# A change to a kernel

A Trainium2 kernel in raw Bass. Each change is traced through the code before it is run; then its result is given, and at the end why.

## The inputs

From the reference program:

~~~python
kernel_name = 'mk_flamingo_gated_d4_seqx_r8_c030b7'
~~~

The reference program's inputs, by name, type and shape:

~~~text
x: float32 [4, 256, 256]
ctx_512: float32 [4, 256, 64]
g_xattn: float32 [4]
g_ffn: float32 [4]
L0_xattn_W_k: float32 [64, 64]
L0_xattn_b_k: float32 [64]
L0_xattn_ln_gamma: float32 [256]
L0_xattn_ln_beta: float32 [256]
L0_ffn_gate_w: float32 [256, 8]
L0_ffn_gate_b: float32 [8]
L0_ffn_expert_w: float32 [8, 256, 256]
L0_ffn_expert_b: float32 [8, 256]
L1_xattn_Wq: float32 [256, 256]
L1_xattn_Wkv_expand: float32 [512, 64]
L1_xattn_Wout: float32 [256, 256]
L1_ffn_w_gate: float32 [1024, 256]
L1_ffn_w_up: float32 [1024, 256]
L1_ffn_w_down: float32 [256, 1024]
L2_xattn_Wq: float32 [64, 64]
L2_xattn_Wk: float32 [64, 64]
L2_xattn_gamma_raw: float32 []
L2_ffn_w12: float32 [8, 256, 256]
L2_ffn_w3: float32 [8, 256, 128]
L2_ffn_router_w: float32 [8, 256]
L2_ffn_expert_bias: float32 [8]
L2_ffn_sw1: float32 [1024, 256]
L2_ffn_sw2: float32 [1024, 256]
L2_ffn_sw3: float32 [256, 1024]
L3_ffn_W_router: float32 [8, 256]
L3_ffn_W_sgate: float32 [1, 256]
L3_ffn_Ws_gate_up: float32 [256, 1408]
L3_ffn_Ws_down: float32 [704, 256]
L3_ffn_We_gate_up: float32 [8, 256, 352]
L3_ffn_We_down: float32 [8, 176, 256]
~~~

## The kernel

This version passes the check below. Parts that the changes do not touch are left out, as marked.

~~~python
from contextlib import ExitStack
import concourse.bass as bass
from concourse import mybir
F32 = mybir.dt.float32
BF16 = mybir.dt.bfloat16
U32 = mybir.dt.uint32
ALU = mybir.AluOpType
ACT = mybir.ActivationFunctionType
X = mybir.AxisListType.X
P = 128
B, S, D, C = 4, 256, 256, 64
T = S // P
DC = D // P
W = T * D
E = 8
H_FFN = 1024
HC = H_FFN // P
# ... lines 18 to 20 left out
NH1, HD1 = 16, 16
NH3, KV3, HD3 = 32, 8, 8
K1 = 6 * HD1
K3 = 6 * HD3
G1 = 4
M1, M3 = G1 * (HD1 + 1), KV3 * (HD3 + 1)
TOPK_ROW = max(1, int(S * 0.3))
ROUNDS = -(-TOPK_ROW // 8)
TURNS = B // 2
# ... lines 30 to 36 left out
class Signal:
    def __init__(self, sem, per=1, credit=0):
        self.sem, self.per, self.credit = sem, per, credit
    def count(self, n, k=None):
        return n * self.per + (self.per if k is None else k) + self.credit
# ... lines 42 to 70 left out
def flamingo_gated(nc, x, ctx_512, g_xattn, g_ffn, W_k0, b_k0, ln_gamma, ln_beta, gate_w, gate_b, expert_w, expert_b,
                   Wq1, Wkv1, Wout1, w_gate, w_up, w_down, Wq2, Wk2, gamma_raw, w12, w3, router_w, expert_bias,
                   sw1, sw2, sw3, W_router, W_sgate, Ws_gate_up, Ws_down, We_gate_up, We_down, consts, out):
    with ExitStack() as ctx:
# ... lines 75 to 79 left out
        xs = sb("xs", [P, B, W])
        adj = sb("adj", [P, B, T * S])
        ctx_all = sb("ctx_all", [P, B, T * C])
# ... lines 83 to 91 left out
        bk_row, bk_col = small.take(C), small.take(1, parts=C)
# ... lines 93 to 95 left out
        raw64 = small.take(3 * C, parts=C)
        wT64 = small.take(3 * C, parts=C)
        wk0T, wq2T, wk2T = (wT64[:, k * C:(k + 1) * C] for k in range(3))
# ... lines 99 to 107 left out
        wq1T, wout1T, wkv1T = sp0.take(DC * D), sp0.take(DC * D), sp0.take(2 * D, parts=C)
# ... lines 109 to 117 left out
        raw_wq1, raw_wkv1, raw_wout1 = sp2.take(W), sp2.take(4 * C), sp2.take(W)
# ... lines 119 to 123 left out
        shared = sb("shared", [P, 6912])
# ... lines 125 to 140 left out
        xn, xnT, cx, ctxT = carve((W,), (W,), (T * C,), (S, F32, C))
        base = (W + W + T * C + S,)
        _, kv0, kvT0, oT0, z0, e0 = carve(base, (T * C,), (S, F32, C), (S, F32, C), (T * S,), (T * S,))
        _, acc0, qkT, sim, work, th, aa = carve(base, (W,), (2 * S, F32, C), (T * S,), (T * S,), (T * S,), (T * S,))
        rexp = [shared[:, t * 2048:(t + 1) * 2048] for t in range(T)]
        _, qT1, kT1, nmax1, sh1, shT1, rec1 = carve(base, (NH1 * S, BF16), (NH1 * S, BF16), (T * NH1,),
                                                    (T * 2 * NH1, BF16), (S, BF16, 2 * NH1), (T * NH1,))
        sph = Space(shared)
        qs1 = [sph.take(T * NH1 * K1, BF16) for _ in range(2)]
        ks1 = [sph.take(T * NH1 * (K1 + 2), BF16) for _ in range(2)]
        rest1 = [late[:, k * W:(k + 1) * W] for k in range(2)]
        sp1 = Space(late, 2 * W + 4 * C)
        vpad1 = [sp1.take(T * NH1 * M1) for _ in range(2)]
# ... lines 154 to 188 left out
        normed = {l: k * B for k, l in enumerate(("l0x", "l0f", "l1x", "l1f", "l2f", "l3x", "l3f"))}
        xn_ready = sig("xn_ready")
        cx_ready = {l: sig(f"{l}_cx_ready") for l in ("l0x", "l0f", "l1x", "l3x")}
        l0_z_ready, l0_e_ready = sig("l0_z_ready"), sig("l0_e_ready")
        l0_pick_ready, rexp_free = sig("l0_pick_ready"), sig("rexp_free", T, 2)
        aa_ready, sim1_ready = sig("aa_ready"), sig("sim1_ready")
        q1_ready, k1_ready = ({l: sig(f"{l}_{n}") for l in ("l1x", "l3x")}
                              for n in ("q1_ready", "k1_ready"))
        qparts_ready, kparts_ready = ({l: sig(f"{l}_{n}") for l in ("l1x", "l3x")}
                                      for n in ("qparts_ready", "kparts_ready"))
        vpad_ready, pads_ready = sem("vpad_ready"), sem("pads_ready")
        shift_ready = {l: sig(f"{l}_shift_ready") for l in ("l1x", "l3x")}
        shift_in = {"l1x": sig("l1x_shift_in", 32), "l3x": sig("l3x_shift_in", 64)}
        v_ready = sig("l3x_v_ready")
        pv_done = {"l1x": sig("l1x_pv_done", NH1 // 2, 2), "l3x": sig("l3x_pv_done", NH3 // 2, 2)}
        xq_ready, y_ready = sig("xq_ready"), sig("y_ready", T)
        yq_ready = sig("yq_ready", T)
        sg2_ready, sg3_ready = sig("sg2_ready", HC + T * E // 2), sig("sg3_ready", SC3 + T * E)
        lg3_ready, sc3_ready = sig("lg3_ready"), sig("sc3_ready")
        x_done = sig("x_done")
        with_credit = (rexp_free, pv_done["l1x"], pv_done["l3x"])
        counts, drains, loop_start = {g: 0 for g in "ABCV"}, [1] * 8, {}
        def plan(loop, turns, **groups):
            loop_start[loop] = list(drains)
            made = {}
            for g, (firsts, wide, keys) in groups.items():
                made[g] = Fills(filled.get(g), counts[g], [psum[:, k * BANK:(k + wide) * BANK] for k in firsts],
                                [bank_drained[k] for k in firsts], [drains[k] for k in firsts], keys, turns)
                counts[g] += turns * len(keys)
                for j in range(len(keys)):
                    drains[firsts[j % len(firsts)]] += turns
            return made
        def streams(*stages):
            return [(k[0], s, *k[1:]) for stage in stages for s in range(2) for k in stage]
        pl = {}
        pl["prep0"] = plan("prep0", 1, A=([0, 1, 2], 1, [("w64",), ("xT", 0), ("xT", 1)]))
        pl["l0x"] = plan("l0x", TURNS, A=([0, 1, 2, 3, 4], 1, streams([("cT",)], [("kv",)], [("oT",)], [("sim",)], [("xT",)])))
        pl["l0f"] = plan("l0f", TURNS,
                         A=([6, 7], 1, streams([("gate",)], [("xT",)])),
                         B=([0, 1, 2, 3], 1, streams([("ex", t, k) for t in range(T) for k in range(E // 2)])),
                         C=([4, 5], 1, streams([("cT",)], [("qk",)], [("sim",)]) + [("AT", 0), ("AT", 1)]))
        pl["prep1"] = plan("prep1", 1, A=([0, 1, 2, 3], 1, [("wq",), ("wkv",), ("wout",)]))
        pl["l1x"] = plan("l1x", TURNS,
                         A=([4, 5], 1, streams([("cT",)],
                                               [("qsT", k) for k in range(4)] + [("ksT", k) for k in range(4)]
                                               + [("max", k) for k in range(12)] + [("shT",)])
                            + [("tok", 0, 0), ("tok", 0, 1), ("oT", 0), ("out", 0), ("AT", 0), ("AT", 1), ("xT", 0),
                               ("xT", 1), ("tok", 1, 0), ("tok", 1, 1), ("oT", 1), ("out", 1)]),
                         B=([0, 2], 2, streams([("q",), ("kv",)], [("sc", k) for k in range(NH1 // 2)])),
                         V=([6], 2, streams([("pv",)])))
        pl["prep1b"] = plan("prep1b", 1, A=([0, 1, 2, 3], 1, [("tern", w, k) for w in range(3) for k in range(2)]))
        pl["prep2a"] = plan("prep2a", 1, A=([0, 1, 2, 3], 1, [("sw", w, k) for w in range(3) for k in range(4)]))
        pl["l1f"] = plan("l1f", TURNS,
                         A=([6, 7], 1, streams([("qT",)], [("xT",)], [("yT", 0), ("yT", 1)], [("dn",)])),
                         B=([0, 1, 2, 3], 1, streams([(w, t, h) for t in range(T) for h in range(2) for w in "gu"])),
                         C=([4, 5], 1, streams([("hT", t, h) for t in range(T) for h in range(2)],
                                               [("had", t, h) for t in range(T) for h in range(2)])))
        pl["prep2b"] = plan("prep2b", 1, A=([0, 1, 2, 3], 1, [("w12", k) for k in range(8)] + [("w3", k) for k in range(4)]
                                           + [("r",)]))
        pl["l2f"] = plan("l2f", TURNS,
                         A=([6, 7], 1, streams([("gate",)]) + [("hrT", 0, t, k) for t in range(T) for k in range(2)]
                            + [("dn", 0), ("xT", 0), ("xT", 1)] + [("hrT", 1, t, k) for t in range(T) for k in range(2)]
                            + [("dn", 1)]),
                         B=([0, 1, 2, 3], 1, streams([("sh", j) for j in range(HC)]
                                                     + [("ro", t, k) for t in range(T) for k in range(E // 2)])))
        pl["l3x"] = plan("l3x", TURNS,
                         A=([4, 5], 1, streams([("qsT", k) for k in range(4)] + [("ksT", k) for k in range(2)]
                                               + [("max", k) for k in range(32)] + [("shT",)])),
                         B=([0, 2], 2, [("sc", 0, k) for k in range(NH3 // 2)] + [("tok", 0)] + [("sc", 1, k) for k in range(2)]
                            + [("xT", 0), ("xT", 1)] + [("sc", 1, k) for k in range(2, NH3 // 2)] + [("tok", 1)]),
                         V=([6], 2, streams([("pv",)])))
        pl["l3f"] = plan("l3f", TURNS,
                         A=([6, 7], 1, streams([("gate",)]) + [("hrT", 0, t, k) for t in range(T) for k in range(3)]
                            + [("dnS", 0), ("dnR", 0), ("xT", 0), ("xT", 1)]
                            + [("hrT", 1, t, k) for t in range(T) for k in range(3)] + [("dnS", 1), ("dnR", 1)]),
                         B=([0, 1, 2, 3], 1, streams([("sh", j) for j in range(SC3)]
                                                     + [("ro", t, k) for t in range(T) for k in range(E)])))
        def q3d(v, *dims):
            names = "abcd"[:len(dims)]
            return v.rearrange(f"p ({' '.join(names)}) -> p {' '.join(names)}", **dict(zip(names, dims)))
# ... lines 269 to 273 left out
        def _(sp):
# ... lines 275 to 279 left out
            for k, w in enumerate((W_k0, Wq2, Wk2)):
                load(raw64[:, k * C:(k + 1) * C], w, "cols")
# ... lines 282 to 295 left out
            load(q3d(raw_wkv1, 4, C), Wkv1.rearrange("(o p) i -> p o i", p=P), "l1a")
# ... lines 297 to 305 left out
            sp.wait_ge(pl["l0f"]["B"].filled, pl["l0f"]["B"].full(TURNS - 1, ("ex", 1, T - 1, E // 2 - 1)))
            load(q3d(raw_sw[2], T, H_FFN), sw3.rearrange("(o p) i -> p o i", p=P), "sw3")
            f = pl["l1x"]["A"]
            with sp.Fori(0, TURNS) as i:
                for s in range(2):
                    sp.wait_ge(f.drained(("shT", s)), f.read(i, ("shT", s)))
                    for r in range(2):
                        sp.dma_start(qT1[s][K1 + r:K1 + r + 1, :], shT1[s][r * NH1:(r + 1) * NH1, :])\
                          .then_inc(shift_in["l1x"].sem, 16)
# ... lines 315 to 339 left out
            with sp.Fori(0, TURNS) as i:
                for s in range(2):
                    n = 2 * i + s
                    sp.wait_ge(x_done.sem, x_done.count(n))
                    sp.dma_start(out_v[n], q3d(xs[:, n, :], T, D)).then_inc(stored, 16)
            sp.wait_ge(stored, 16 * B)
        @block.gpsimd
        def _(pool):
# ... lines 348 to 372 left out
            for s in range(2):
                v = vpad1[s].rearrange("p (n x) -> p n x", x=G1 * M1)
                for k in range(G1):
                    at = k * (M1 + HD1 + 1) + HD1
                    pool.memset(v[:, :, at:at + 1], 1.0)
            pool.wait_ge(rexp_free.sem, rexp_free.count(B - 1))
            for s in range(2):
                pool.memset(ks1[s].rearrange("p (h k) -> p h k", k=K1 + 2)[:, :, K1:], 1.0)
            pool.drain().then_inc(vpad_ready, 1)
            with pool.Fori(0, TURNS) as i:
                for s in range(2):
                    for t in range(T):
                        rows = slice(t * H_FFN, (t + 1) * H_FFN)
                        pool.wait_ge(y_ready.sem, y_ready.count(2 * i + s, t + 1))
# ... lines 387 to 394 left out
            for s in range(2):
                pool.memset(vpad3[s], 0.0)
                pool.memset(qs3[s].rearrange("p (h k) -> p h k", k=64)[:, :, K3:], 0.0)
                kv = ks3[s].rearrange("p (h k) -> p h k", k=64)
                pool.memset(kv[:, :, K3:K3 + 2], 1.0)
                pool.memset(kv[:, :, K3 + 2:], 0.0)
# ... lines 401 to 405 left out
            with pool.Fori(0, TURNS) as i:
                for s in range(2):
                    n = 2 * i + s
                    pool.wait_ge(cx_ready["l3x"].sem, cx_ready["l3x"].count(n))
                    own_instruction(pool)
                    for t in range(T):
                        pool.tensor_copy(diagonal3(s, t)[:, :, 0:HD3],
                                         cx[s][:, t * C:(t + 1) * C].rearrange("p (j k) -> p j k", k=HD3))
                    pool.drain().then_inc(v_ready.sem, 1)
        @block.tensor
        def _(pe):
# ... lines 417 to 432 left out
            def turn_next(loop, i, group="A"):
                for s in range(2):
                    pe.wait_ge(xn_ready.sem, xn_ready.count(normed[loop] + 2 * i + 2 + s))
# ... lines 436 to 439 left out
            def turn_cx(f, i, s):
                turn(f, i, ("cT", s), [(C, t * P, cx[s][:, t * C:(t + 1) * C]) for t in range(T)], ident)
# ... lines 442 to 444 left out
            turn(pl["prep0"]["A"], 0, ("w64",), [(C, k * C, raw64[:, k * C:(k + 1) * C]) for k in range(3)], ident)
            for s in range(2):
                pe.wait_ge(xn_ready.sem, xn_ready.count(s))
                turn_x(pl["prep0"]["A"], 0, s, ("xT", s), xn[s])
            next_turned(pl["prep0"]["A"], 0)
            def turn_adjacency(f, i, n, a):
                pe.wait_ge(aa_ready.sem, aa_ready.count(n))
# ... lines 452 to 455 left out
            with pe.Fori(0, TURNS) as i:
                for s in range(2):
                    pe.wait_ge(cx_ready["l0x"].sem, cx_ready["l0x"].count(2 * i + s))
                    turn_cx(f, i, s)
                for s in range(2):
                    pe.wait_ge(f.drained(("cT", s)), f.read(i, ("cT", s)))
                    pe.wait_ge(f.drained(("kv", s)), f.empty(i, ("kv", s)))
                    v = f.slot(("kv", s))
                    for t in range(T):
                        pe.matmul(v[:, t * C:(t + 1) * C], ctxT[s][:, t * P:(t + 1) * P], wk0T, start=True, stop=True)
                    pe.matmul(v[0:C, S:2 * S], wk0T, ctxT[s], start=True, stop=True).then_inc(f.filled, 1)
                for s in range(2):
                    pe.wait_ge(f.drained(("kv", s)), f.read(i, ("kv", s)))
                    pe.wait_ge(f.drained(("oT", s)), f.empty(i, ("oT", s)))
                    v = f.slot(("oT", s))
                    for t in range(T):
                        mm = pe.matmul(v[0:C, 0:S], kv0[s][:, t * C:(t + 1) * C], xnT[s][:, t * S:(t + 1) * S],
# ... lines 473 to 487 left out
            with pe.Fori(0, TURNS) as i:
                for s in range(2):
                    pe.wait_ge(cx_ready["l0f"].sem, cx_ready["l0f"].count(2 * i + s))
                    turn_cx(fc, i, s)
# ... lines 492 to 499 left out
                for s in range(2):
                    pe.wait_ge(fc.drained(("cT", s)), fc.read(i, ("cT", s)))
# ... lines 502 to 504 left out
                    pe.matmul(v[0:C, 0:S], wq2T, ctxT[s], start=True, stop=True)
                    pe.matmul(v[0:C, S:2 * S], wk2T, ctxT[s], start=True, stop=True).then_inc(fc.filled, 1)
# ... lines 507 to 532 left out
            for key, raw in ((("wq",), raw_wq1), (("wout",), raw_wout1)):
                if key == ("wout",):
                    turn(f, 0, ("wkv",), [(C, o * P, raw_wkv1[:, o * C:(o + 1) * C]) for o in range(4)], ident)
                turn_x(f, 0, 0, key, raw)
            def attention(layer, i, turn_columns, score_max, n_max, nshift, sh, score_exp, values, n_exp, token_blocks,
                          first_results=None):
                fm, fe = pl[layer]["A"], pl[layer]["B"]
                def shift(s):
                    pe.wait_ge(shift_ready[layer].sem, shift_ready[layer].count(2 * i + s))
# ... lines 542 to 548 left out
                def exponentials(s, between):
                    pe.wait_ge(shift_in[layer].sem, shift_in[layer].count(2 * i + s))
                    for m in range(n_exp + 1):
# ... lines 552 to 561 left out
                        else:
                            pe.wait_ge(fe.drained(("sc", s, m - 1)), fe.read(i, ("sc", s, m - 1)))
# ... lines 564 to 572 left out
                rest = list(range(head, n_max))
                cut = [len(rest) * m // (n_exp + 1) for m in range(n_exp + 2)]
                exponentials(0, [rest[cut[m]:cut[m + 1]] for m in range(n_exp + 1)])
# ... lines 576 to 580 left out
            banks_free("l1x")
            fa, fb = pl["l1x"]["A"], pl["l1x"]["B"]
            def turn_columns1(i, s):
                for name, ready, stack, pitch in (("qsT", qparts_ready, qs1, K1), ("ksT", kparts_ready, ks1, K1 + 2)):
                    pe.wait_ge(ready["l1x"].sem, ready["l1x"].count(2 * i + s))
                    for k in range(4):
                        turn(fa, i, (name, s, k), [(pitch, j * S + t * P, stack[s][:, (t * NH1 + 4 * k + j) * pitch:
                                                                                   (t * NH1 + 4 * k + j + 1) * pitch])
# ... lines 589 to 591 left out
            def max1(i, s, k):
# ... lines 593 to 595 left out
                for j, h in enumerate(heads):
                    pe.matmul(v[:, j * nk:(j + 1) * nk], qT1[s][0:K1, h * S + t * P:h * S + (t + 1) * P],
                              kT1[s][0:K1, h * S:h * S + nk], start=True, stop=True)
# ... lines 599 to 601 left out
            def exp1(i, s, m):
                pe.wait_ge(fb.drained(("sc", s, m)), fb.empty(i, ("sc", s, m)))
                v = fb.slot(("sc", s, m))
                for j in range(2):
                    h, o = 2 * m + j, j * BANK
                    for t, at, nq in ((0, o, S), (1, o + S, P)):
                        pe.matmul(v[:, at:at + nq], kT1[s][0:K1 + 2, h * S + t * P:h * S + (t + 1) * P],
                                  qT1[s][0:K1 + 2, h * S + t * P:(h + 1) * S], start=True, stop=True)
                        mm = pe.matmul(v[:, at:at + P], identb, mask_k, start=False, stop=True, skip_group_check=True)
                mm.then_inc(fb.filled, 1)
            def values1(s, m):
                pv, p = pl["l1x"]["V"].slot(("pv", s)), pexp1[m % 2]
                for j in range(2):
                    h, o = 2 * m + j, j * (S + P)
                    g, first, last = h // G1, h % G1 == 0, h % G1 == G1 - 1
                    pe.matmul(pv[0:M1, g * S:(g + 1) * S], vpad1[s][:, h * M1:(h + 1) * M1], p[:, o:o + S],
                              start=first, stop=last)
                    mm = pe.matmul(pv[0:M1, g * S + P:(g + 1) * S], vpad1[s][:, (NH1 + h) * M1:(NH1 + h + 1) * M1],
                                   p[:, o + S:o + S + P], start=False, stop=last, skip_group_check=True)
                return mm
            def token_blocks1(s, t):
                return [(P, g * M1, oT13[s][0:M1, g * S + t * P:g * S + (t + 1) * P]) for g in range(NH1 // G1)]
            def turn_heads(i, s):
                pe.wait_ge(fa.drained(("tok", s, 1)), fa.read(i, ("tok", s, 1)))
                turn_x(fa, i, s, ("oT", s), rest1[s])
            def project(i, s):
                pe.wait_ge(fa.drained(("oT", s)), fa.read(i, ("oT", s)))
                pe.wait_ge(fa.drained(("out", s)), fa.empty(i, ("out", s)))
                v = fa.slot(("out", s))
                for t in range(T):
                    for c in range(DC):
                        mm = pe.matmul(v[:, t * D:(t + 1) * D], xoT1[s][:, c * S + t * P:c * S + (t + 1) * P],
                                       wout1T[:, c * D:(c + 1) * D], start=(c == 0), stop=(c == DC - 1))
                mm.then_inc(fa.filled, 1)
            def first_results(i, m):
                if m == 4:
                    turn_heads(i, 0)
                elif m == 6:
# ... lines 640 to 648 stand in the diff
                        for c in range(DC):
# ... lines 650 to 655 stand in the diff
                    for t in range(T):
                        mm = pe.matmul(v[:, t * BANK:(t + 1) * BANK], ctxT[s][:, t * P:(t + 1) * P], wkv1T,
                                       start=True, stop=True)
                    mm.then_inc(fb.filled, 1)
                attention("l1x", i, turn_columns1, max1, 12, 2 * NH1, sh1, exp1, values1, NH1 // 2, token_blocks1, first_results)
                turn_heads(i, 1)
                project(i, 1)
                next_turned(fa, i)
            banks_free("prep1b")
            f = pl["prep1b"]["A"]
            pe.wait_ge(tern_ready, 1)
            for w in range(2):
                for c in range(DC):
                    turn(f, 0, ("tern", w, c), [(P, o * P, tern[w][:, o * D + c * P:o * D + (c + 1) * P])
                                                for o in range(HC)], identb, BF16)
            for k in range(2):
                turn(f, 0, ("tern", 2, k), [(P, (c % 4) * D + o * P, tern[2][:, o * H_FFN + c * P:o * H_FFN + (c + 1) * P])
                                            for c in range(4 * k, 4 * k + 4) for o in range(T)], identb, BF16)
            f = pl["prep2a"]["A"]
            pe.wait_ge(ld["sw12"], 16 * 2)
            for w in range(2):
                for k in range(4):
                    c, half = k // 2, k % 2
                    turn(f, 0, ("sw", w, k), [(P, j * P, raw_sw[w][:, (4 * half + j) * D + c * P:(4 * half + j) * D + (c + 1) * P])
                                              for j in range(4)], ident)
            pe.wait_ge(ld["sw3"], 16)
            for k in range(4):
                turn(f, 0, ("sw", 2, k), [(P, j * D + o * P, raw_sw[2][:, o * H_FFN + (2 * k + j) * P:o * H_FFN + (2 * k + j + 1) * P])
# ... lines 684 to 686 left out
            with pe.Fori(0, TURNS) as i:
                for s in range(2):
                    pe.wait_ge(xq_ready.sem, xq_ready.count(2 * i + s))
# ... lines 690 to 719 left out
                for s in range(2):
                    for t in range(T):
                        pe.wait_ge(yq_ready.sem, yq_ready.count(2 * i + s, t + 1))
# ... lines 723 to 764 left out
            fa, fb = pl["l2f"]["A"], pl["l2f"]["B"]
# ... lines 766 to 809 left out
            fa, fb = pl["l3x"]["A"], pl["l3x"]["B"]
            def turn_queries3(i, s, fills):
                pe.wait_ge(qparts_ready["l3x"].sem, qparts_ready["l3x"].count(2 * i + s))
# ... lines 813 to 815 left out
            def turn_keys3(i, s):
                pe.wait_ge(kparts_ready["l3x"].sem, kparts_ready["l3x"].count(2 * i + s))
# ... lines 818 to 823 left out
            def shift3(i, s):
                pe.wait_ge(shift_ready["l3x"].sem, shift_ready["l3x"].count(2 * i + s))
# ... lines 826 to 836 left out
            def exp3(i, s, m):
                pe.wait_ge(fb.drained(("sc", s, m)), fb.empty(i, ("sc", s, m)))
                v = fb.slot(("sc", s, m))
# ... lines 840 to 856 left out
            def exponentials3(i, s, between):
                fv, n_exp = pl["l3x"]["V"], NH3 // 2
                pe.wait_ge(shift_in["l3x"].sem, shift_in["l3x"].count(2 * i + s))
                for m in range(n_exp + 1):
# ... lines 861 to 863 left out
                    if m == 0:
                        pe.wait_ge(fv.drained(("pv", s)), fv.empty(i, ("pv", s)))
                        pe.wait_ge(v_ready.sem, v_ready.count(2 * i + s))
                    else:
                        pe.wait_ge(fb.drained(("sc", s, m - 1)), fb.read(i, ("sc", s, m - 1)))
# ... lines 869 to 885 left out
            def batches3(i, last):
                def second(m, at):
                    prefix3(i, 1, m, at)
                def following(m, at):
                    if m == 1 and at == 0:
                        turn_next("l3x", i, "B")
# ... lines 892 to 909 left out
            fa, fb = pl["l3f"]["A"], pl["l3f"]["B"]
# ... lines 911 to 959 left out
        def _(act):
            def move(f, i, key, dst, view, scale=1.0):
                act.wait_ge(f.filled, f.full(i, key))
                v = f.slot(key)
                act.activation(dst, view(v), ACT.Copy, scale=scale).then_inc(f.drained(key), 1)
# ... lines 965 to 969 left out
            move(pl["prep0"]["A"], 0, ("w64",), wT64, lambda v: v[0:C, 0:3 * C])
            act.wait_ge(const_ready, 1)
            def move_next(f, i):
                for s in range(2):
                    move(f, i, ("xT", s), xnT[s], lambda v: v[:, 0:W])
            move_next(pl["prep0"]["A"], 0)
            f = pl["l0x"]["A"]
            with act.Fori(0, TURNS) as i:
                for s in range(2):
                    move(f, i, ("cT", s), ctxT[s], lambda v: v[0:C, 0:S])
                for s in range(2):
                    move(f, i, ("oT", s), oT0[s], lambda v: v[0:C, 0:S])
                move_next(f, i)
                for s in range(2):
                    act.wait_ge(l0_z_ready.sem, l0_z_ready.count(2 * i + s))
# ... lines 985 to 993 left out
            with act.Fori(0, TURNS) as i:
                for s in range(2):
                    move(fc, i, ("cT", s), ctxT[s], lambda v: v[0:C, 0:S])
                for s in range(2):
                    move(fc, i, ("qk", s), qkT[s], lambda v: v[0:C, :])
# ... lines 999 to 1004 left out
                    else:
                        act.activation(adj[:, 2 * i + 1, :], v, ACT.Copy, scale=1.0 / 16).then_inc(fc.drained(("sim", s)), 1)
                for s in range(2):
                    n = 2 * i + s
                    act.wait_ge(l0_pick_ready.sem, l0_pick_ready.count(n))
                    for t in range(T):
                        act.wait_ge(rexp_free.sem, rexp_free.free(n, t))
                        for k in range(E // 2):
                            act.wait_ge(fb.filled, fb.full(i, ("ex", s, t, k)))
                            v = fb.slot(("ex", s, t, k))
                            for a in range(2):
                                e = 2 * k + a
                                last = act.activation(rexp[t][:, e * D:(e + 1) * D], v[:, a * D:(a + 1) * D], ACT.Relu,
                                                      scale=pick[s][:, t, e:e + 1])
                            last.then_inc(fb.drained(("ex", s, t, k)), 1)
                move_next(fa, i)
            f = pl["prep1"]["A"]
            move(f, 0, ("wq",), wq1T, whole)
            move(f, 0, ("wkv",), wkv1T, lambda v: v[0:C, :])
            move(f, 0, ("wout",), wout1T, whole)
            def first_parts(places, src, hd, at, n):
                step = 1 if n < 3 else 2
                heads = src.rearrange("p (h k) -> p h k", k=hd)
                dst = places[:, :, at * hd:(at + n * step) * hd].rearrange("p h (a k) -> p h a k", a=n)[:, :, :, 0:hd]
                return act.activation(dst, heads.unsqueeze(2).broadcast_to([P, heads.shape[1], n, hd]), ACT.Copy)
            def turned_queries(layer, i, s, rows, qT, fills=range(4)):
                f = pl[layer]["A"]
                for k in fills:
                    move(f, i, ("qsT", s, k), qT[s][0:rows, k * 1024:(k + 1) * 1024], lambda v: v[0:rows, :].bitcast(BF16))
            fa, fb = pl["l1x"]["A"], pl["l1x"]["B"]
# ... lines 1035 to 1048 stand in the diff
                        last = first_parts(kv[:, t], v[:, t * BANK:t * BANK + D], HD1, 0, 3)
                    last.then_inc(k1_ready["l1x"].sem, 1)
                for s in range(2):
                    turned_queries("l1x", i, s, K1, qT1)
                act.wait_ge(aa_ready.sem, aa_ready.count(TURNS - 1 + i))
                act.activation(sim1, adj[:, 2 * i + 1, :], ACT.Copy)
                act.activation(th1, adj[:, 2 * i + 1, :], ACT.Tanh, scale=0.5).then_inc(sim1_ready.sem, 1)
                for s in range(2):
                    for m in range(NH1 // 2):
                        if s == 1 and m == 5:
                            move(fa, i, ("oT", 0), xoT1[0], whole)
                        act.wait_ge(fb.filled, fb.full(i, ("sc", s, m)))
                        v = fb.slot(("sc", s, m))
                        act.wait_ge(pv_done["l1x"].sem, pv_done["l1x"].free(2 * i + s, m))
                        act.activation(q3d(pexp1[m % 2], 2, S + P), q3d(v, 2, BANK)[:, :, 0:S + P], ACT.Exp,
                                       scale=HD1 ** -0.5).then_inc(fb.drained(("sc", s, m)), 1)
                move_next(fa, i)
                move(fa, i, ("oT", 1), xoT1[1], whole)
            f = pl["prep1b"]["A"]
            for w, dst in ((0, wgT), (1, wuT), (2, wdT)):
                for k in range(2):
                    move(f, 0, ("tern", w, k), dst[:, k * H_FFN:(k + 1) * H_FFN], lambda v: v.bitcast(BF16))
            f = pl["prep2a"]["A"]
            for w, dst in ((0, sw1T), (1, sw2T), (2, sw3T)):
                for k in range(0, 4, 2):
                    move(f, 0, ("sw", w, k), dst[:, k * BANK:(k + 1) * BANK], whole)
            fa, fb, fc = (pl["l1f"][g] for g in "ABC")
            with act.Fori(0, TURNS) as i:
                for s in range(2):
                    move(fa, i, ("qT", s), xqT[s], lambda v: v.bitcast(BF16)[:, 0:W])
# ... lines 1079 to 1085 left out
                for s in range(2):
                    for t in range(T):
                        for h in range(2):
                            at = t * H_FFN + h * BANK
                            move(fc, i, ("hT", s, t, h), hb[s][:, at:at + BANK], whole)
                for s in range(2):
                    for t in range(T):
                        move(fc, i, ("had", s, t, 0), ha[s][:, t * H_FFN:t * H_FFN + BANK], whole)
                move_next(fa, i)
            f = pl["prep2b"]["A"]
            for k in range(0, 8, 2):
                move(f, 0, ("w12", k), w12T[:, k * BANK:(k + 1) * BANK], whole)
            for k in range(0, 4, 2):
                move(f, 0, ("w3", k), w3T[:, k * BANK:(k + 1) * BANK], whole)
            move(f, 0, ("r",), rT, lambda v: v[:, 0:DC * (2 * E + 1)])
            fa, fb = pl["l2f"]["A"], pl["l2f"]["B"]
            with act.Fori(0, TURNS) as i:
# ... lines 1103 to 1106 left out
                def move_hidden(s):
                    for t in range(T):
                        for k in range(2):
                            at = (t * E + 4 * k) * P
                            move(fa, i, ("hrT", s, t, k), hrT2[s][:, at:at + 4 * P], whole)
# ... lines 1112 to 1126 left out
            fa, fb = pl["l3x"]["A"], pl["l3x"]["B"]
            def first_parts3(i, s):
                qv = qs3[s].rearrange("p (h k) -> p h k", k=64)
                kv = ks3[s].rearrange("p (h u k) -> p h u k", u=2, k=64)
                act.wait_ge(xn_ready.sem, xn_ready.count(normed["l3x"] + 2 * i + s))
                first_parts(qv, xn[s], HD3, 0, 2)
                first_parts(qv, xn[s], HD3, 5, 1).then_inc(q1_ready["l3x"].sem, 1)
                act.wait_ge(cx_ready["l3x"].sem, cx_ready["l3x"].count(2 * i + s))
                for u in range(2):
                    last = first_parts(kv[:, :, u], cx[s], HD3, 0, 3)
                last.then_inc(k1_ready["l3x"].sem, 1)
            def batches3(i, last):
                for s in range(2):
# ... lines 1140 to 1142 left out
                    for m in range(NH3 // 2):
# ... lines 1144 to 1147 left out
                        act.wait_ge(fb.filled, fb.full(i, ("sc", s, m)))
                        v = fb.slot(("sc", s, m))
                        act.wait_ge(pv_done["l3x"].sem, pv_done["l3x"].free(2 * i + s, m))
                        act.activation(pexp3[m % 2], v, ACT.Exp, scale=HD3 ** -0.5).then_inc(fb.drained(("sc", s, m)), 1)
# ... lines 1152 to 1156 left out
            fa, fb = pl["l3f"]["A"], pl["l3f"]["B"]
            with act.Fori(0, TURNS) as i:
                for s in range(2):
                    act.wait_ge(lg3_ready.sem, lg3_ready.count(2 * i + s))
# ... lines 1161 to 1164 left out
                def move_hidden(s):
                    for t in range(T):
                        for k in range(3):
                            n, at = min(4, RC3 - 4 * k) * P, (t * RC3 + 4 * k) * P
                            move(fa, i, ("hrT", s, t, k), hrT3[s][:, at:at + n], lambda v: v[:, 0:n])
# ... lines 1170 to 1186 left out
        def _(dve):
# ... lines 1188 to 1227 left out
            def take_context(layer, n, s):
                dve.tensor_copy(cx[s], ctx_all[:, n, :]).then_inc(cx_ready[layer].sem, 1)
# ... lines 1230 to 1269 left out
            with dve.Fori(0, TURNS) as i:
                for s in range(2):
                    take_context("l0x", 2 * i + s, s)
                for s in range(2):
                    dve.wait_ge(f.filled, f.full(i, ("kv", s)))
                    v = f.slot(("kv", s))
                    dve.tensor_tensor(q3d(kv0[s], T, C), q3d(v[:, 0:T * C], T, C),
                                      bk_row.unsqueeze(1).broadcast_to([P, T, C]), ALU.add)
                    dve.tensor_scalar(kvT0[s], v[0:C, S:2 * S], bk_col, None, ALU.add).then_inc(f.drained(("kv", s)), 1)
# ... lines 1279 to 1295 left out
                for s in range(2):
                    n = 2 * i + s
                    dve.wait_ge(l0_e_ready.sem, l0_e_ready.count(n))
# ... lines 1299 to 1335 left out
            with dve.Fori(0, TURNS) as i:
# ... lines 1337 to 1345 left out
                for s in range(2):
# ... lines 1347 to 1352 left out
                    for t in range(T):
                        dve.wait_ge(fb.drained(("ex", s, t, E // 2 - 1)), fb.read(i, ("ex", s, t, E // 2 - 1)))
                        dve.tensor_reduce(acc0[s][:, t * D:(t + 1) * D], rexp[t].rearrange("p (e d) -> p d e", e=E), X,
                                          ALU.add).then_inc(rexp_free.sem, 1)
# ... lines 1357 to 1362 left out
            def rest_of_parts(hd, src, first, second, third, rest, read):
                last = dve.tensor_tensor(rest, src, first, ALU.subtract)
                if read is not None:
                    last.then_inc(read, 1)
                dve.drain()
                for dst in second:
                    dve.tensor_copy(dst, rest)
                dve.drain()
                return dve.tensor_tensor(third, rest, second[0], ALU.subtract)
# ... lines 1372 to 1391 left out
                for t in range(T):
                    last = dve.tensor_tensor(lo(t), nmax(t), hi(t), ALU.subtract)
                last.then_inc(shift_ready[layer].sem, 1)
                dve.wait_ge(f.filled, f.full(i, ("shT", s)))
                v = f.slot(("shT", s))
                dve.tensor_copy(shT, v[0:shT.shape[0], 0:S // 2].bitcast(BF16)).then_inc(f.drained(("shT", s)), 1)
            def sums_of_values(layer, i, s, rows):
                f = pl[layer]["V"]
                dve.wait_ge(pv_done[layer].sem, pv_done[layer].count(2 * i + s))
                dve.tensor_copy(oT13[s][0:rows, :], f.slot(("pv", s))[0:rows, :]).then_inc(f.drained(("pv", s)), 1)
            def weighted(f, i, s, kv, hd, rec, dst, one_slot):
                g = D // kv // hd
                for t in range(T):
                    key = ("tok", s) if one_slot else ("tok", s, t)
                    dve.wait_ge(f.filled, f.full(i, key))
                    at = t * BANK if one_slot else 0
                    v = f.slot(key)[:, at:at + g * kv * (hd + 1)]
                    r = rec[s][:, t * g * kv:(t + 1) * g * kv]
                    dve.reciprocal(r, v.rearrange("p (h k) -> p h k", k=hd + 1)[:, :, hd])
                    dve.drain()
                    last = dve.tensor_tensor(dst[s][:, t * D:(t + 1) * D].rearrange("p (j g k) -> p g j k", j=kv, g=g),
                                             v.rearrange("p (g j k) -> p g j k", g=g, k=hd + 1)[:, :, :, 0:hd],
                                             q3d(r, g, kv).unsqueeze(3).broadcast_to([P, g, kv, hd]), ALU.mult)
                    if t == T - 1 or not one_slot:
                        last.then_inc(f.drained(key), 1)
            fa, fb = pl["l1x"]["A"], pl["l1x"]["B"]
            dve.wait_ge(vpad_ready, 1)
            FIRST, EARLY = 4, 6
            with dve.Fori(0, TURNS) as i:
                for s in range(2):
                    take_context("l1x", 2 * i + s, s)
                for s in range(2):
                    n = 2 * i + s
                    def place(stack, pitch, a):
                        return stack[s].rearrange("p (t h k) -> p t h k", t=T, k=pitch)[:, :, :, a * HD1:(a + 1) * HD1]
                    rest = rest1[s].rearrange("p (t h k) -> p t h k", t=T, k=HD1)
                    dve.wait_ge(q1_ready["l1x"].sem, q1_ready["l1x"].count(n))
                    vq = fb.slot(("q", s))[:, 0:W].rearrange("p (t h k) -> p t h k", t=T, k=HD1)
                    rest_of_parts(HD1, vq, place(qs1, K1, 0), [place(qs1, K1, a) for a in (2, 3)], place(qs1, K1, 4), rest,
                                  fb.drained(("q", s))).then_inc(qparts_ready["l1x"].sem, 1)
                    dve.wait_ge(k1_ready["l1x"].sem, k1_ready["l1x"].count(n))
                    own_instruction(dve)
                    dve.drain()
                    vkv = q3d(fb.slot(("kv", s)), T, BANK)
                    rest_of_parts(HD1, vkv[:, :, 0:D].rearrange("p t (h k) -> p t h k", k=HD1), place(ks1, K1 + 2, 0),
                                  [place(ks1, K1 + 2, a) for a in (1, 3)], place(ks1, K1 + 2, 5), rest, None)\
                        .then_inc(kparts_ready["l1x"].sem, 1)
                    vd = vpad1[s].rearrange("p (t g x) -> p t g x", t=T, x=G1 * M1)
                    vv = vkv[:, :, D:2 * D].rearrange("p t (g l k) -> p t g l k", l=G1, k=HD1)
                    for l in range(G1):
                        at = l * (M1 + HD1 + 1)
                        last = dve.tensor_copy(vd[:, :, :, at:at + HD1], vv[:, :, :, l])
                    last.then_inc(fb.drained(("kv", s)), 1)
                for s in range(2):
                    turned_keys("l1x", i, s, 4, K1 + 2, kT1)
                    def reduce1(k):
                        nm = q3d(nmax1[s], T, NH1)
                        if k < 4:
                            return nm[:, 0, 4 * k:4 * k + 4], lambda v: q3d(v, 4, P)
                        return nm[:, 1, 2 * k - 8:2 * k - 6], lambda v: q3d(v, 2, S)
                    def adjacency(k):
                        if k == FIRST:
                            dve.wait_ge(sim1_ready.sem, sim1_ready.count(i))
                            own_instruction(dve)
                        if FIRST <= k < FIRST + EARLY:
                            take_largest(sim1, work1, range(k - FIRST, k - FIRST + 1))
                    sh = sh1[s].rearrange("p (t r h) -> p t r h", t=T, r=2)
                    maxima("l1x", i, s, 12, reduce1, lambda t: q3d(nmax1[s], T, NH1)[:, t], lambda t: sh[:, t, 0],
                           lambda t: sh[:, t, 1], shT1[s], adjacency if s == 1 else None)
                def add_projected(s):
                    dve.wait_ge(fa.filled, fa.full(i, ("out", s)))
                    n, v = 2 * i + s, fa.slot(("out", s))
                    dve.scalar_tensor_tensor(xs[:, n, :], v, gt[:, 1:2], xs[:, n, :], ALU.mult, ALU.add)\
                       .then_inc(fa.drained(("out", s)), 1)
                sums_of_values("l1x", i, 0, M1)
                norm_next(i)
                weighted(fa, i, 0, NH1, HD1, rec1, rest1, False)
# ... lines 1469 to 1472 left out
                sums_of_values("l1x", i, 1, M1)
                weighted(fa, i, 1, NH1, HD1, rec1, rest1, False)
# ... lines 1475 to 1573 left out
            fa, fb = pl["l2f"]["A"], pl["l2f"]["B"]
            with dve.Fori(0, TURNS) as i:
# ... lines 1576 to 1596 left out
                for s in range(2):
                    n = 2 * i + s
                    for j in range(HC):
                        dve.wait_ge(fb.filled, fb.full(i, ("sh", s, j)))
                        v = fb.slot(("sh", s, j))
                        dve.wait_ge(sg2_ready.sem, sg2_ready.count(n, j + 1))
                        dve.tensor_tensor(hsT2[s][:, j * S:(j + 1) * S], v[:, S:2 * S], sg2[fb.index[("sh", s, j)] % 4],
                                          ALU.mult).then_inc(fb.drained(("sh", s, j)), 1)
                    for t in range(T):
                        if s == 1:
                            dve.wait_ge(fa.filled, fa.full(i, ("hrT", 0, t, 1)))
                        for k in range(E // 2):
                            dve.wait_ge(fb.filled, fb.full(i, ("ro", s, t, k)))
                            v, sg = fb.slot(("ro", s, t, k)), sg2[fb.index[("ro", s, t, k)] % 4]
                            dve.wait_ge(sg2_ready.sem, sg2_ready.count(n, HC + t * E // 2 + k + 1))
# ... lines 1612 to 1624 left out
            fb = pl["l3x"]["B"]
            def split3(i, s):
                n = 2 * i + s
                qv = qs3[s].rearrange("p (h k) -> p h k", k=64)
                kv = ks3[s].rearrange("p (h u k) -> p h u k", u=2, k=64)
                def place(v, a):
                    return v[:, :, a * HD3:(a + 1) * HD3]
                dve.wait_ge(q1_ready["l3x"].sem, q1_ready["l3x"].count(n))
                rest_of_parts(HD3, xn[s].rearrange("p (h k) -> p h k", k=HD3), place(qv, 0),
                              [place(qv, a) for a in (2, 3)], place(qv, 4), rest3[s].rearrange("p (h k) -> p h k", k=HD3),
                              None).then_inc(qparts_ready["l3x"].sem, 1)
                dve.wait_ge(k1_ready["l3x"].sem, k1_ready["l3x"].count(n))
                own_instruction(dve)
                dve.drain()
                rest = rest3[s][:, 0:T * C].rearrange("p (h k) -> p h k", k=HD3)
                rest_of_parts(HD3, cx[s].rearrange("p (h k) -> p h k", k=HD3), place(kv[:, :, 0], 0),
                              [place(kv[:, :, u], a) for u in range(2) for a in (1, 3)], place(kv[:, :, 0], 5), rest, None)
                dve.tensor_tensor(place(kv[:, :, 1], 5), rest, place(kv[:, :, 0], 1), ALU.subtract)\
# ... lines 1643 to 1680 left out
            fa, fb = pl["l3f"]["A"], pl["l3f"]["B"]
            with dve.Fori(0, TURNS) as i:
# ... lines 1683 to 1690 left out
                for s in range(2):
                    dve.wait_ge(sc3_ready.sem, sc3_ready.count(2 * i + s))
# ... lines 1693 to 1704 left out
                for s in range(2):
                    n = 2 * i + s
                    for j in range(SC3):
                        dve.wait_ge(fb.filled, fb.full(i, ("sh", s, j)))
                        r, v = min(P, H_S3 - j * P), fb.slot(("sh", s, j))
                        dve.wait_ge(sg3_ready.sem, sg3_ready.count(n, j + 1))
                        dve.tensor_tensor(hsT3[s][0:r, j * S:(j + 1) * S], v[0:r, S:2 * S],
                                          sg3[fb.index[("sh", s, j)] % 4][0:r, :], ALU.mult).then_inc(fb.drained(("sh", s, j)), 1)
                    for t in range(T):
                        if s == 1:
                            dve.wait_ge(fa.filled, fa.full(i, ("hrT", 0, t, 2)))
                        for e in range(E):
                            dve.wait_ge(fb.filled, fb.full(i, ("ro", s, t, e)))
                            v, sg = fb.slot(("ro", s, t, e)), sg3[fb.index[("ro", s, t, e)] % 4]
                            dve.wait_ge(sg3_ready.sem, sg3_ready.count(n, SC3 + t * E + e + 1))
# ... lines 1720 to 1742 left out
def kernel(**inputs):
# ... lines 1744 to 1762 left out
    args.append(nc.dram_tensor("out_0", (B, S, D), _mybir.dt.float32, kind="ExternalOutput").ap())
# ... lines 1764 to 1766 left out
~~~

## The check

Each version is built for the chip and then run in the instruction-level simulator with its race detector on. The run must end, and the outputs must be finite and agree with the reference within bounds. A version can fail by a data race, a semaphore race, a deadlock, NaN or inf, wrong values, a read of memory that it has not written, or a refusal by the build. The simulator fills memory that was never written with NaN and refuses most reads of bytes that still belong to an earlier tile.

## Change 1, to the kernel above

~~~diff
--- before.py
+++ after.py
@@ -640,9 +640,6 @@
                     project(i, 0)
             with pe.Fori(0, TURNS) as i:
                 for s in range(2):
-                    pe.wait_ge(cx_ready["l1x"].sem, cx_ready["l1x"].count(2 * i + s))
-                    turn_cx(fa, i, s)
-                for s in range(2):
                     pe.wait_ge(fb.drained(("q", s)), fb.empty(i, ("q", s)))
                     v = fb.slot(("q", s))
                     for t in range(T):
@@ -650,6 +647,10 @@
                             mm = pe.matmul(v[:, t * D:(t + 1) * D], xnT[s][:, c * S + t * P:c * S + (t + 1) * P],
                                            wq1T[:, c * D:(c + 1) * D], start=(c == 0), stop=(c == DC - 1))
                     mm.then_inc(fb.filled, 1)
+                    if s == 0:
+                        for b in range(2):
+                            pe.wait_ge(cx_ready["l1x"].sem, cx_ready["l1x"].count(2 * i + b))
+                            turn_cx(fa, i, b)
                     pe.wait_ge(fa.drained(("cT", s)), fa.read(i, ("cT", s)))
                     pe.wait_ge(fb.drained(("kv", s)), fb.empty(i, ("kv", s)))
                     v = fb.slot(("kv", s))
@@ -1035,14 +1036,15 @@
             act.drain()
             with act.Fori(0, TURNS) as i:
                 for s in range(2):
-                    move(fa, i, ("cT", s), ctxT[s], lambda v: v[0:C, 0:S])
-                for s in range(2):
                     qv = qs1[s].rearrange("p (h k) -> p h k", k=K1)
                     kv = ks1[s].rearrange("p (t h k) -> p t h k", t=T, k=K1 + 2)
                     act.wait_ge(fb.filled, fb.full(i, ("q", s)))
                     v = fb.slot(("q", s))[:, 0:W]
                     first_parts(qv, v, HD1, 0, 2)
                     first_parts(qv, v, HD1, 5, 1).then_inc(q1_ready["l1x"].sem, 1)
+                    if s == 0:
+                        for b in range(2):
+                            move(fa, i, ("cT", b), ctxT[b], lambda v: v[0:C, 0:S])
                     act.wait_ge(fb.filled, fb.full(i, ("kv", s)))
                     v = fb.slot(("kv", s))
                     for t in range(T):
~~~

### Trace

1. The diff, by hunk.
   - Hunk 1 (PE, `l1x`): removes the leading loop that waits on `cx_ready["l1x"]` and calls `turn_cx` (A fills, banks 4 and 5).
   - Hunk 2 (PE): puts both waits and both `turn_cx` calls after the `("q", 0)` matmuls (banks 0-1) and before `("kv", 0)` (banks 2-3).
   - Hunk 3 (ACT): removes the two leading `("cT", s)` moves into `ctxT`, and puts both after `first_parts` for stream 0, which reads bank 0 and writes `qs1[0]`.

2. Does the fill order still match the plan? A lists cT0, cT1, then qsT; PE still issues cT0, cT1 first. B is `streams([("q",), ("kv",)], ...)`: q0, kv0, q1, kv1, then sc. PE gives q0, cT0, cT1, kv0, q1, kv1. Inside A and inside B nothing swaps, so every `full`, `empty` and `read` count keeps its value.

3. Can PE, ACT and DVE form a cycle? Turn 0: PE fills q0 and waits for cx counts 1 and 2. DVE supplies both through `take_context` before its first `q1_ready` wait. ACT waits for q0, writes `qs1[0]`, raises `q1_ready` to 1, then moves cT0 and cT1. PE's kv0 waits for cT0's drain. q1 waits for DVE to drain q0, which needs only `q1_ready`. kv1 waits for cT1's drain, already given, and for kv0's. Turn 1, the last, has cx counts 3 and 4, again at DVE's loop head. No wait points backwards.

4. Does q0 now overwrite bank 0 too early in turn 1? B has 20 fills a turn; index 18, `("sc", 1, 6)`, is the last in banks 0-1. ACT drains it, and q0's own `fb.empty` wait is retained. In turn 0 `banks_free("l1x")` precedes the loop, and q0's empty wait covers `("wq",)`. `wkv` in bank 1 depends on `banks_free`, whose body is left out, but that call is unchanged.

5. Are q0's operands ready without the cx wait? `wq1T` is moved by ACT from bank 0, whose drain q0 awaits. `xnT` is moved by ACT in the preceding `move_next`; in turn 1 PE has called `next_turned(fa, i)` first. Context data play no part in this product.

6. Are `ctxT` and `cx` protected? PE reads `cx[b]` only after its retained cx wait. ACT writes `ctxT[b]` after cT is filled. In turn 1 the prior readers were turn 0's kv matmuls; ACT awaited those kv fills, and PE increments sit on the last matmul. The Trainium skill's PSUM page says engine-attached updates fire on completion and matmuls complete in program order. Closed.

7. The removed cx wait also carried DVE's history to ACT. What can `first_parts(..., qs1[0])` meet in turn 1? Old `qs1[0]` was read by the qsT transposes, whose fills ACT awaited. DVE's writes preceded `qparts_ready`, which PE awaited before those transposes. That closes it.

8. Turn 0 is different. `qs1[0]` takes 2*16*96 = 3072 bf16, or fp32 words 0-1535 of `shared`; `rexp[0]` is words 0-2047. DVE's last read of `rexp[0]` is the `l0f` reduction for n=3, t=0. Formerly cx passed `dve.wait_ge(vpad_ready, 1)` and DVE's queue. ACT now has no printed wait on `rexp_free` for that last read: the preceding line is only `act.drain()`.
   Is another chain present? q0 follows `banks_free("l1x")` and the final `l0f` xT fills; those follow `xn_ready` counts for the next layer. If DVE normalises after its reductions, or drains AT after them, q0 inherits the order. Those DVE lines (1357 to 1362) and PE lines 507 to 532 are left out. Neither proof nor failure follows from print.

9. Do other new early writes touch that storage? `qs1[1]` and `ks1` writes remain after the cT moves, hence after cx and Pool's `vpad_ready`. The constants at `ks1[..., K1:]` stay protected. Only `qs1[0]` is exposed.

10. Legality and bank use: no operand shape changes. ACT reads bank 0 while PE uses banks 4 and 5. DVE reads q after ACT's `q1_ready`, so those bank-0 reads stay ordered.

11. The risk is ACT's first `qs1[0]` write over `rexp[0]`, a possible data race. The printed chain through `xn_ready`, xT and `banks_free` probably covers it; counts and progress close everywhere else. The forecast is a pass, held with moderate confidence.

Verdict before the run: it passes the check (chance of passing: 70 in 100).

### Result

The version failed with a data race.

~~~text
RaceCondition: Single-core race (core 0)
WRITE(shared) without proper synchronization with prior op READ(shared) which is DVE instruction #388, but this WRITE is only synchronized with DVE instructions through #387.
Prior Instruction I-5693 : DVE TensorReduce wait:S[bank3_drained]>=R[DVE_tmp_5515] out=[dt.float32@arena1_set+1408:[[6400, 128], [1, 256]]] in=[dt.float32@shared_set:[[6912, 128], [1, 256], [256, 8]]] op=AluOpType.add axis=AxisListType.X  update:S[rexp_free]++1
Current Instruction I-4100 : ACT Activation wait:S[filled_B]>=R[Activation_tmp_4097] out=[dt.bfloat16@shared_set:[[13824, 128], [96, 32], [1, 32]]] in=[dt.float32@psum_set:[[4096, 128], [16, 32], [0, 2], [1, 16]], 0, 1, 0] func=ActivationFunctionType.Copy 
~~~

## Trying a fix

Step 8 found this fault: the TensorReduce (#388) reads `rexp[0]`, eight 256-word rows from word 0 of `shared`, while `first_parts` writes `qs1[0]` there. ACT knows DVE only through #387. ACT must await the last `rexp_free` count, as Pool does.

~~~diff
--- before.py
+++ after.py
@@ -1035,4 +1035,5 @@
             fa, fb = pl["l1x"]["A"], pl["l1x"]["B"]
             act.drain()
+            act.wait_ge(rexp_free.sem, rexp_free.count(B - 1))
             with act.Fori(0, TURNS) as i:
                 for s in range(2):
~~~

`rexp_free.count(B - 1)` is 3*2 + 2 + 2 = 10, the count Pool already awaits: eight reductions and a credit of two. It orders every `rexp` read before ACT's first `qs1[0]` write. Those reductions need only ACT drains from `l0f`, which precede the wait in ACT's queue, so no cycle arises. In turn 1 the qsT chain protects `qs1[0]`. The remaining risk is a second alias of `shared` in left-out lines that the first race hid. Chance of passing: 88 in 100.

The patched version passed the check.

The run confirms that waiting for `rexp_free` cures the race with the rest of change 1 in place; the patched version was not run on a chip. The count of 10 also waits for the t=1 reduction, which `qs1[0]` does not touch; 9 would cover t=0. The try's "need only ACT drains" looks only at the wait printed before each reduction; what stands ahead of the reductions in DVE's queue is partly left out. No cycle arises even so: before the change ACT's first `cT` move in `l1x` already waited, through `cx_ready["l1x"]` and `vpad_ready`, for the same count of 10.

## Why change 1 failed

Between compute instructions, reused memory needs an order between its old readers and its new writer: on one engine by a wait or an explicit drain, between engines, as here, by one wait or by a chain of waits. Before the change ACT's cT move followed `cx_ready["l1x"]`, which DVE raised after `dve.wait_ge(vpad_ready, 1)`, and Pool raised that only after its `rexp_free` wait. The Trainium skill's architecture page says that the engines run in parallel and that unsynchronised access to shared memory is a real hazard, so results on a chip can be wrong.

The trace in hindsight. Step 8 found the exact pair, then set it aside with "Neither proof nor failure follows from print", and step 11 assumed that the chain through `xn_ready`, xT and `banks_free` "probably covers it".

The message refutes that: with this chain in place, ACT was ordered after DVE only through #387. The printed counts point the same way. `turn_next` waits for `normed[loop] + 2 * i + 2 + s`. In the last `l0f` turn that is 4+2+2+s, entries 8 and 9, which are `l1x` batches 0 and 1. Their normalisation needs nothing from batch 3, so nothing in the data puts it after that batch's reduction. In `l1x`, `norm_next(i)` likewise stands before `sums_of_values("l1x", i, 1, M1)`. Pool's explicit `rexp_free` wait before it writes `ks1` showed that a write over `rexp` needs an order after the reductions.

Step 7 correctly closes turn 1, and the bank, fill and deadlock counts of steps 2 to 4 recount correctly. Step 9 is also right: in the failing version, as in the patched version, `qs1[1]` and `ks1` follow the cT moves.

To carry over. When a wait is moved behind other accesses, list every reuse of memory by those accesses that the wait's whole chain protected, and name another wait, chain of waits or, on one engine, explicit drain that orders each. A wait on the next layer's batches 0 and 1 does not by itself order the last batch's reads.
